# Regular path: transpose and group-sum completions signalled through the product matmul count `p_W`

A Trainium2 kernel in raw Bass, reviewed for correctness before it was run.

## The reference

~~~python
import numpy as np
import jax
import jax.numpy as jnp
def _softmax(x, axis=-1):
    return jax.nn.softmax(x, axis=axis)
def _gelu(x):
    return jax.nn.gelu(x, approximate=True)
def _silu(x):
    return jax.nn.silu(x)
def _sigmoid(x):
    return jax.nn.sigmoid(x)
def _layernorm(x, axis=-1, eps=1e-05):
    m = jnp.mean(x, axis=axis, keepdims=True)
    v = jnp.var(x, axis=axis, keepdims=True)
    return (x - m) / jnp.sqrt(v + eps)
def _scatter_add(tgt, idx, src, axis=0):
    return tgt.at[idx].add(src)
def _segment_sum(src, seg, n):
    return jax.ops.segment_sum(src, seg, n)
kernel_name = 'mk_gnn_resnorm_d2_gnn_r16_fe69d6'
def setup_inputs(seed: int=0):
    np.random.seed(seed)
    _w = jnp.asarray
    def _rec_inputs():
        import jax
        import jax.numpy as jnp
        _gk = jax.random.key(seed)
        x = -0.0004402 + 1 * jax.random.normal(jax.random.fold_in(_gk, 1), (6250, 16), jnp.float32)
        src = jax.random.randint(jax.random.fold_in(_gk, 2), (200000,), 0, 6250, jnp.int32)
        dst = jax.random.randint(jax.random.fold_in(_gk, 3), (200000,), 0, 6250, jnp.int32)
        _o = jnp.argsort(dst, stable=True)
        src = src[_o]
        dst = dst[_o]
        edge_attr_16 = -3.57403e-05 + 0.999761 * jax.random.normal(jax.random.fold_in(_gk, 12), (200000, 16), jnp.float32)
        return (x, src, dst, edge_attr_16)
    x, src, dst, edge_attr_16 = _rec_inputs()
    def _L0_gnn_setup():
        import jax, jax.numpy as jnp
        import numpy as np
        N_NODES = 1875
        N_EDGES = 18750
        IN_FEATS = 16
        OUT_FEATS = 16
        EDGE_DIM = 16
        key = jax.random.key(seed)
        ks = jax.random.split(key, 8)
        feat = jax.random.normal(ks[0], (N_NODES, IN_FEATS), dtype=jnp.float32)
        efeat = jax.random.normal(ks[1], (N_EDGES, EDGE_DIM), dtype=jnp.float32)
        W_msg = jax.random.normal(ks[2], (EDGE_DIM, IN_FEATS * OUT_FEATS), dtype=jnp.float32) * 0.1
        b_msg = jnp.zeros((IN_FEATS * OUT_FEATS,), dtype=jnp.float32)
        W_attn = jax.random.normal(ks[3], (EDGE_DIM, IN_FEATS * OUT_FEATS), dtype=jnp.float32) * 0.1
        b_attn = jnp.zeros((IN_FEATS * OUT_FEATS,), dtype=jnp.float32)
        src = jax.random.randint(ks[4], (N_EDGES,), 0, N_NODES, dtype=jnp.int32)
        dst = jax.random.randint(ks[5], (N_EDGES,), 0, N_NODES, dtype=jnp.int32)
        return {'feat': feat, 'efeat': efeat, 'W_msg': W_msg, 'b_msg': b_msg, 'W_attn': W_attn, 'b_attn': b_attn, 'src': src, 'dst': dst}
    _L0_gnn_all = _L0_gnn_setup()
    _L0_gnn_in = {k: v for k, v in _L0_gnn_all.items() if k in ('W_msg', 'b_msg', 'W_attn', 'b_attn')}
    del _L0_gnn_all
    def _L1_gnn_setup():
        import jax, jax.numpy as jnp
        import numpy as np
        N_NODES = 6250
        N_EDGES = 200000
        D_FEAT = 16
        key = jax.random.key(seed)
        k1, k2, k3 = jax.random.split(key, 3)
        x = jax.random.normal(k1, (N_NODES, D_FEAT), dtype=jnp.float32)
        edge_index = jax.random.randint(k2, (2, N_EDGES), 0, N_NODES, dtype=jnp.int64)
        edge_attr = jax.random.normal(k3, (N_EDGES, D_FEAT), dtype=jnp.float32)
        return {'x': x, 'edge_index': edge_index, 'edge_attr': edge_attr}
    _L1_gnn_all = _L1_gnn_setup()
    _L1_gnn_in = {k: v for k, v in _L1_gnn_all.items() if k in ()}
    del _L1_gnn_all
    return {'x': x, 'src': src, 'dst': dst, 'edge_attr_16': edge_attr_16, 'L0_gnn_W_msg': _L0_gnn_in['W_msg'], 'L0_gnn_b_msg': _L0_gnn_in['b_msg'], 'L0_gnn_W_attn': _L0_gnn_in['W_attn'], 'L0_gnn_b_attn': _L0_gnn_in['b_attn']}
def reference(x, src, dst, edge_attr_16, L0_gnn_W_msg, L0_gnn_b_msg, L0_gnn_W_attn, L0_gnn_b_attn):
    import jax
    import jax.numpy as jnp
    def _L0_gnn_ref(feat, efeat, W_msg, b_msg, W_attn, b_attn, src, dst):
        import jax, jax.numpy as jnp
        import numpy as np
        N_NODES = 1875
        N_EDGES = 18750
        IN_FEATS = 16
        OUT_FEATS = 16
        EDGE_DIM = 16
        N, in_f = feat.shape
        E = efeat.shape[0]
        w_m = (efeat @ W_msg + b_msg).reshape(E, in_f, -1)
        w_a = (efeat @ W_attn + b_attn).reshape(E, in_f, -1)
        h_src = feat[src][:, :, None]
        e1 = w_m * h_src
        e2 = w_a * h_src
        seg_max = jax.ops.segment_max(e2, dst, num_segments=N)
        ex = jnp.exp(e2 - seg_max[dst])
        denom = jax.ops.segment_sum(ex, dst, num_segments=N)
        attn = ex / denom[dst]
        ft = jax.ops.segment_sum(e1 * attn, dst, num_segments=N)
        return ft.sum(axis=1)
    def _L1_gnn_ref(x, edge_index, edge_attr):
        import jax, jax.numpy as jnp
        import numpy as np
        N_NODES = 6250
        N_EDGES = 200000
        D_FEAT = 16
        nb_node = x.shape[0]
        dst = edge_index[1]
        sums = jax.ops.segment_sum(edge_attr, dst, num_segments=nb_node)
        counts = jax.ops.segment_sum(jnp.ones((edge_attr.shape[0],), dtype=edge_attr.dtype), dst, num_segments=nb_node)
        denom = jnp.where(counts > 0, counts, jnp.ones_like(counts))
        return sums / denom[:, None]
    edge_index = jnp.stack([src, dst])
    x = _layernorm(x + _L0_gnn_ref(x, edge_attr_16, L0_gnn_W_msg, L0_gnn_b_msg, L0_gnn_W_attn, L0_gnn_b_attn, src, dst), axis=-1)
    x = _layernorm(x + _L1_gnn_ref(x, edge_index, edge_attr_16), axis=-1)
    return x
_drawn_inputs = setup_inputs
def setup_inputs(seed=0):
    import zlib
    import numpy as np
    out = dict(_drawn_inputs(seed))
    spreads = {'L0_gnn_b_msg': (0.0, 0.1), 'L0_gnn_b_attn': (0.0, 0.1)}
    factors = {}
    for name, (base, spread) in spreads.items():
        noise = np.random.default_rng([zlib.crc32(name.encode()), seed]).standard_normal(out[name].shape)
        drawn = base * np.exp(spread * noise) if base else spread * noise
        out[name] = jnp.asarray(drawn.astype(out[name].dtype))
    for name, factor in factors.items():
        out[name] = (out[name] * factor).astype(out[name].dtype)
    return out
~~~

## The kernel before

This version passed the check below.

Parts that the change does not touch are left out, as marked.

~~~python
import concourse.bass as bass
from concourse import mybir
from contextlib import ExitStack
import math
N = 6250
E = 200000
L = 8
NC = 49
NP = 128 * NC
EB = 512
NB = 391
EC = 1563
EP = 128 * EC
CH = 32
NQ = 49
NT = 239
NS = NT
ARENA = 47824
RC = 240
NR = 128 * RC
RW = 64
DW = 640
MW = 640
ZROW = NR + RC
K = 100
BIG = -1.0e35
NONE = 100000.0
PADS = -1.0e25
LOW = -3.0e38
WIDE = 880.0
NQE = 4
def plan(upto):
    done, t = [-5, -1], 0
    while len(done) < NQ:
        if upto(t + 1) >= min(CH * (len(done) + 1), EC):
            done.append(t)
        else:
            t += 1
    cover = [max(q for q in range(NQ) if done[q] + 5 <= t) for t in range(RC)]
    return upto, {t: q for q, t in enumerate(done)}, cover
FULL = plan(lambda t: min(EC, 64 + 8 * t))
RCAPS = [56, 45, 43, 41, 40, 40, 39, 38, 38, 37, 37, 36, 36, 35, 35, 35, 34, 34, 34, 33, 33, 33, 32, 32, 32, 32, 31, 31, 31,
         30, 30, 30, 30, 29, 29, 29, 28, 28, 28, 27, 27, 26, 26, 25, 25, 24, 23, 22]
RANKS = [1, 2, 3, 4, 5, 0] + list(range(6, NC - 1))
CAPS = [38] + [RCAPS[x] for x in RANKS]
CAND = 8
RK1 = NC - 1
MAIN = NC - 13
REST = NC - MAIN
BATCH = [(0, REST - 4), (REST - 4, REST - 2), (REST - 2, REST)]
DEG = [c + c % 2 for c in CAPS]
BINS = 64
LOB, HB = 21, 26
NBT = NB + 5
FAKE = 32 * (NP - N)
HALF = [0] + [12 + math.ceil(5.5 * math.sqrt(32 * c)) for c in range(1, NC + 1)]
WLO = max(h - 32 * c for c, h in enumerate(HALF))
CUTC = [1, CAND + 1, 28, NC + 1]
RUNLO = [WLO + 32 * c - HALF[c] for c in CUTC[0:3]]
RUNHI = [WLO + 32 * (c - 1) + HALF[c - 1] for c in CUTC[1:4]]
PART = [sum(c >= x for x in CUTC[1:3]) for c in range(NC + 1)]
BY_ACT = [c for c in range(1, NC + 1) if c % 5 in (2, 4)]
BY_DVE = [c for c in range(1, NC + 1) if c not in BY_ACT]
def sizes(d):
    return min((s for s in ([8] * e + [6] * f for e in range(9) for f in range(4)) if sum(s) == d), key=len)
GRP, FIRST, LAST = [], [], []
for k in range(NC):
    FIRST.append(len(GRP))
    for a, n in enumerate(sizes(DEG[k])):
        GRP.append((k, sum(sizes(DEG[k])[:a]), n, a))
    LAST.append(len(GRP) - 1)
NGR = len(GRP)
PAIR, FROM = [], []
for g in range(NGR):
    FROM.append(len(PAIR))
    PAIR += [(g, 2 * x) for x in range(GRP[g][2] // 2)]
FROM.append(len(PAIR))
RING = 64
AT, OLD, at, held = [], [], 0, []
for g in range(NGR):
    n = GRP[g][2]
    if at + n > RING:
        at = 0
    over = [h for h, lo, m in held if lo < at + n and at < lo + m]
    held = [(h, lo, m) for h, lo, m in held if h not in over] + [(g, at, n)]
    AT.append(at)
    OLD.append(max(over) if over else None)
    at += n
STEPS, MADE, USED, p, c = [], {}, {}, 0, 0
while c < NGR:
    i = len(STEPS)
    cons = c if MADE.get(LAST[GRP[c][0]], i) < i else None
    spare = cons is not None and p < NGR and i % 12 == 6 and c + 1 < NGR and p > LAST[GRP[c + 1][0]]
    prod = p if not spare and p < NGR and (OLD[p] is None or USED.get(OLD[p], i) <= i - 2) else None
    STEPS.append((prod, cons))
    if prod is not None:
        MADE[p] = i
        p += 1
    if cons is not None:
        USED[c] = i
        c += 1
CUTS = [(0, 16), (16, 32), (32, RK1)]
FR = 80
FAT, FOLD, at, held = [], [], 0, []
for g in range(NGR):
    k, n = GRP[g][0], GRP[g][2]
    if at + n > FR:
        at = 0
    over = [h for h, lo, m in held if lo < at + n and at < lo + m] + [LAST[k - 4]] * (k >= 4)
    held = [(h, lo, m) for h, lo, m in held if h not in over] + [(g, at, n)]
    FAT.append(at)
    FOLD.append(max(over) if over else None)
    at += n
SEGS = [[g] for g in range(LAST[0] + 1)]
for g in range(LAST[0] + 1, NGR):
    if GRP[g][0] < NC - 1 and g > FIRST[GRP[g][0]] and FAT[g] > FAT[g - 1]:
        SEGS[-1].append(g)
    else:
        SEGS.append([g])
HMS = [x + 1 for x, seg in enumerate(SEGS) for g in seg]
FINS = {USED[LAST[k]]: k for k in range(NC)}
NST = len(STEPS) + 4
NORMS = [p for p, c in STEPS].index(FIRST[MAIN + 4] + 2)
ADDS = [c for p, c in STEPS[-8:] if p is None]
def KEPT(n):
    return (n + 1) // 2
def gnn_kernel(nc, xt, dst, src, ea, eat, es, wc, cst, cst2, out):
    f32, bf16, i32 = mybir.dt.float32, mybir.dt.bfloat16, mybir.dt.int32
    ALU, ACT, AX = mybir.AluOpType, mybir.ActivationFunctionType, mybir.AxisListType
    RECD = nc.dram_tensor("rec_d", [EP, RW], i32, kind="Internal").ap()
    RTD = nc.dram_tensor("rt_d", [NR, 4], f32, kind="Internal").ap()
    NIDD = nc.dram_tensor("nid_d", [NR + 2], f32, kind="Internal").ap()
    E0D = nc.dram_tensor("e0_d", [NR], f32, kind="Internal").ap()
    CND = nc.dram_tensor("cn_d", [NR], f32, kind="Internal").ap()
    MKD = nc.dram_tensor("mk_d", [RC, MW], f32, kind="Internal").ap()
    FLD = nc.dram_tensor("fl_d", [2, RC], f32, kind="Internal").ap()
    FLGD = nc.dram_tensor("flg_d", [RC, L * 128], bf16, kind="Internal").ap()
    YD = nc.dram_tensor("y_d", [NP, 32], f32, kind="Internal").ap()
    DTD = nc.dram_tensor("dt_d", [ZROW + 1, DW], f32, kind="Internal").ap()
    ctx = ExitStack()
    with ctx:
        def sb(name, shape, dt=f32):
            return ctx.enter_context(nc.sbuf_tensor(name, shape, dt))
        def sem(name):
            return ctx.enter_context(nc.semaphore(name))
        AR = sb("AR", [128, ARENA])
        def arena(lowest=0):
            used = [lowest]
            def take(shape, dt=f32):
                size = math.prod(shape[1:])
                words = size // 2 if dt == bf16 else size
                lo = used[0]
                used[0] += words + words % 2
                assert used[0] <= ARENA, used[0]
                x = AR[0:shape[0], lo:lo + words]
                x = x if dt == f32 else x.bitcast(dt)
                dims = "abcd"[:len(shape) - 1]
                if len(shape) > 2:
                    x = x.rearrange(f"p ({' '.join(dims)}) -> p {' '.join(dims)}", **dict(zip(dims, shape[1:])))
                return x
            return take
        gen, reg = arena(), arena()
        prep = arena(ARENA - 25496)
        CUM = prep([128, HB, RK1])
        KI = prep([128, RK1], i32)
        OHK = prep([128, RK1, NC])
        RH = prep([128, RK1, 2, NC])
        OHQ = prep([128, RK1, 128])
        ONES = prep([128, 128])
        FB = prep([128, NB])
        JK = prep([128, 512])
        WF = prep([17, 512])
        WD = prep([17, 512])
        FLW = prep([1, 512], bf16)
        WH = prep([17, 3, 512], bf16)
        WSQ = prep([17, 512])
        BK = prep([128, EB])
        WRUN = [prep([128, hi - lo]) for lo, hi in zip(RUNLO, RUNHI)]
        FI, FF = WRUN[1][0:1, 0:NB].bitcast(i32), WRUN[2][0:1, 0:NB]
        JK2 = prep([128, 512])
        JKA = prep([128, 2, 512])
        CS2 = prep([128, 352])
        NB05, SCL, OFS, KKC = (CS2[:, 50 * x:50 * x + 50] for x in range(4))
        WWC, PADM, RPOS = CS2[:, 200:250], CS2[:, 250:299], CS2[:, 300:300 + NC]
        RAW = prep([128, 50])
        RAT = prep([128, 50])
        E5 = prep([128, 1])
        RI = prep([128, 3], i32)
        R0 = prep([128, 1], i32)
        SRC0 = prep([128, CAPS[0]], i32)
        KEY, KT, HOT = (prep([128, CAND]) for _ in range(3))
        KM, EC0 = (prep([128, 1]) for _ in range(2))
        RK = prep([128, RK1])
        WV = prep([1, 4])
        QE = EC // NQE + 1
        XLO = 16 * FR + 17 * max(DEG[0::3])
        XL = arena(XLO)([125, 800])
        chk = arena(XLO + 800)
        EAL = chk([128, 2, 16 * QE])
        SQ = chk([128, 2, 16, QE + 1], bf16)
        NRM = sb("NRM", [128, 8])
        WID = sb("WID", [1, 4])
        SELN = sb("SELN", [128, 1])
        SELD = sb("SELD", [128, 1])
        E0I = sb("E0I", [128, NC], i32)
        CS = sb("CS", [128, 884])
        IDN, TRI, E127 = CS[:, 0:128], CS[:, 128:256], CS[:, 256:257]
        NVAL, RID, IO8 = CS[:, 257:307], CS[:, 307:547], CS[:, 547:555]
        SENT, ONE = CS[0:1, 555:557], CS[0:1, 557:685]
        IOTA, CAPB = CS[:, 692:820], CS[:, 820 + LOB:820 + LOB + HB]
        KO = CS[:, 868:868 + CAND]
        IDB = sb("IDB", [128, 128], bf16)
        BC = sb("BC", [128, 50])
        QF = sb("QF", [128, 50])
        QI = sb("QI", [128, 50], i32)
        EM = gen([128, 3, L * 512])
        BF = RH.rearrange("p c v k -> p (c v k)")[:, 0:4096].rearrange("p (b e) -> p b e", b=8)
        CB = sb("CB", [128, 50])
        SS = sb("SS", [128, 50])
        DG = sb("DG", [128, NC])
        T1 = gen([128, NC])
        TI = gen([128, NC], i32)
        TJ = gen([128, NC], i32)
        NRW = gen([128, NC])
        INC = gen([128, NC])
        OFF = gen([128, 1])
        NV = gen([128, NC, 4])
        TOT = sb("TOT", [1, 1], i32)
        SI = gen([128, NC], i32)
        GI = gen([128, NC], i32)
# ... lines 231 to 233 left out
        GJ = gen([128, NC], i32)
        GK = gen([128, NC], i32)
        ZR = gen([128, RC])
        FLGT = EM[0:120, 0, 0:1024].bitcast(bf16).rearrange("p (h j r) -> p h j r", h=2, j=L)
        M1 = EM[:, 2, 0:960]
        RT = EM[:, 2, 960:1920].rearrange("p (c w) -> p c w", w=4)
        F4 = EM[:, 2, 1920:2880].rearrange("p (w c) -> p w c", w=4)
        F5 = EM[:, 2, 2880:3840].rearrange("p (w c) -> p w c", w=4)
        CX = gen([4, 132])
        CT = gen([4, 128])
        CY = gen([128, 4])
# ... lines 245 to 247 left out
        RE = gen([128, RC])
        RCN = gen([128, RC])
        RN = gen([128, RC])
        TN = gen([120, 2, 130])
        TE = gen([120, 2, 128])
        TC = gen([120, 2, 128])
        MKT = gen([120, 2, MW])
        FLT = gen([120, 2, 2])
        FLG2 = gen([128, 2, 2, RC])
        NID = gen([128, RC])
        E0 = gen([128, RC], i32)
        CNT = gen([128, RC])
        INV = EM[:, 0, 2176:4096].rearrange("p (c j) -> p c j", j=L)
        VAL = gen([128, RC, L])
        FLO = gen([128, RC, L])
        DI = gen([128, DW])
        WS = sb("WS", [K, 512], bf16)
        chunks = [(4096 * q, min(CH, EC - CH * q)) for q in range(NQ)]
        SR = gen([128, EC], i32)
        RB = gen([128, 2, CH, RW])
        REC = gen([128, 4, L * RW])
        HM = gen([128, 2, L * 16])
        LT = sb("LT", [K, 3, L * 128], bf16)
        MA = gen([128, 1024])
        MX = gen([128, 256])
        MF = gen([128, 256])
        MT = gen([128, 2, 256])
        MK = gen([128, 3, MW])
        MC = gen([128, RC, 4])
        U = gen([128, 4, 128])
        UA = gen([128, 128])
        DNS = gen([128, 4, DW])
        EV = gen([128, 3, L * 16])
        GC = 7
        NG = NC // GC
        EMF = EM[:, :, :].rearrange("p b e -> p (b e)")
        DTT = EMF[:, 0:2 * GC * DW].rearrange("p (b c w) -> p b c w", b=2, w=DW)
        RR = EMF[:, 2 * GC * DW:2 * GC * DW + 256 * GC]
        FLR = EMF[0:120, 0:4 * DW].rearrange("p (h k w) -> p h k w", h=2, w=DW)
        FXS = EMF[0:120, 4 * DW:6 * DW].rearrange("p (h w) -> p h w", w=DW)
        QW = 2 * RC
        SCR = [EMF[:, 4096 + QW * i:4096 + QW * i + QW] for i in range(16)]
        RSH = gen([128, 2, RC + 1])
        CSH = gen([128, 3, 2, RC + 1])
        RBF = RB[:, :, :, :].rearrange("p b c w -> p (b c w)")
        LN, TP = RBF[:, 0:256 * GC], RBF[:, 256 * GC:512 * GC]
        VALF = VAL[:, :, :].rearrange("p c j -> p (c j)")
        FT, SA = (VALF[:, 16 * NC * k:16 * NC * k + 16 * NC].rearrange("p (c k) -> p c k", k=16) for k in range(2))
        XN = gen([128, NC, 16])
        Y = gen([128, NC, 16])
        Y2 = gen([128, NC, 16])
        ST = gen([128, 4, NC])
        RCN2 = gen([128, NC])
        HGF = reg([128, 16 * FR])
# ... lines 302 to 304 left out
        XE = reg([128, 17 * sum(xtop)], i32)
        RM = reg([128, max(DEG), 16])
        XP = reg([128, roff[1] + max(DEG[1::2]), K], bf16)
        VLD = reg([128, BINS])
        FLR2 = reg([128, 2, BINS])
        MXC = reg([128, 2, 28])
        CM = reg([128, 2, NC])
        RRT = reg([128, 256])
        TPT = reg([128, 256])
        DNR = reg([128, 512])
        FT2 = reg([128, 2, 16])
        OUTR = reg([128, NC, 32])
        RCG = reg([128, NC])
        DEGR = reg([128, NC])
        POS = reg([128, NC])
        NODE = reg([128, NC], i32)
        EMR = reg([128, RING * 512])
        PKI, DGI = (EMR[:, 64 * x:64 * x + NC].bitcast(i32) for x in range(2))
        YN = reg([128, NC, 32])
        spare = XP[:, max(DEG[MAIN - 1:]):roff[1], :].rearrange("p j k -> p (j k)").bitcast(f32)
        XNN = spare[:, 0:16 * NC].rearrange("p (c w) -> p c w", w=16)
        STN = spare[:, 16 * NC:19 * NC].rearrange("p (x c) -> p x c", c=NC)
        STI = spare[:, 16 * NC:19 * NC].bitcast(i32).rearrange("p (x c) -> p x c", c=NC)
        STS = spare[:, 19 * NC:19 * NC + 3 * REST].rearrange("p (x c) -> p x c", c=REST)
        SSI = spare[:, 19 * NC:19 * NC + 3 * REST].bitcast(i32).rearrange("p (x c) -> p x c", c=REST)
        YS = CS[:, 128:128 + 16 * REST].rearrange("p (c w) -> p c w", w=16)
        SQS = YN[:, 0:REST, 0:16]
        YB = YN[:, :, 0:16]
        SUF = sb("SUF", [128, HB])
        CNTB = sb("CNTB", [128, HB])
        LASTP = sb("LASTP", [128, HB + 1])
        VIO = sb("VIO", [128, 1])
        RCL = sb("RCL", [128, REST])
        PW = ctx.enter_context(nc.psum_tensor("PW", [128, 4, 512], f32))
        PTB = ctx.enter_context(nc.psum_tensor("PTB", [128, L * 128], bf16))
        PX = ctx.enter_context(nc.psum_tensor("PX", [128, 3, 512], f32))
        PMB = PX[:, 0, :]
        PWF = PW[:, :, :].rearrange("p b x -> p (b x)")
        OH = PWF[:, 512:512 + HB * RK1].rearrange("p (b c) -> p b c", c=RK1)
        DGC, QFR, KF, PK, FE1 = (PWF[:, 1760 + RK1 * x:1760 + RK1 * x + RK1] for x in range(5))
        BASE = PWF[:, 2000:2000 + HB]
        PDN = PX[:, 1:3, :].rearrange("p b e -> p (b e)")
        PDR = PX[:, 2, :]
        PAIRS = [PW[:, 0:2, :], PW[:, 2:4, :]]
        EXP = PX[:, 0:2, :].rearrange("p b e -> p (b e)")
# ... lines 350 to 355 left out
        S = {n: sem(n) for n in names}
# ... lines 357 to 409 left out
        def _(sp):
# ... lines 411 to 448 left out
            def general():
# ... lines 450 to 486 left out
                def copies(t):
                    if t >= 3:
                        sp.wait_ge(S["p_W"], 4 * (t - 3) + 4)
                    sp.dma_start(LT[99:100, t % 3, :], FLGD[t:t + 1, :]).then_inc(d_lt[t % 3], 16)
                    sp.wait_ge(S["a_T"], t + 1)
# ... lines 492 to 522 left out
                def stored(nt):
                    for u in range(nt - 3, nt):
                        store(u)
                    for b in range(4):
                        sp.wait_ge(d_st[b], 16 * len(range(b, nt, 4)))
                runs(masks, stored)
                ends = DTD[0:NR, :].rearrange("(h t r) w -> t h r w", h=2, r=128)
# ... lines 530 to 540 left out
        def _(g):
# ... lines 542 to 587 left out
            def regular():
# ... lines 589 to 596 left out
                def feats(k):
                    g.wait_ge(d_xe[k % 3], 16 * (k // 3 + 1))
                    for h in range(FIRST[k] + (k == 1), LAST[k] + 1):
                        if FOLD[h] is not None:
                            g.wait_ge(S["v_mult"], FROM[FOLD[h] + 1])
                        if h == FIRST[k] + 1 and k + 1 < NC:
                            runs_of(k + 1)
# ... lines 604 to 648 left out
                for b, (lo, hi) in enumerate(BATCH):
                    if hi < REST:
# ... lines 651 to 654 left out
                        norm(lo, hi)
                    else:
                        g.wait_ge(S["v_ys"], 1)
                    if b == 0:
# ... lines 659 to 662 left out
            def general():
# ... lines 664 to 680 left out
                def feats(c0, c1):
                    for c in range(c0, c1):
                        q = c // CH
                        if q >= 2 and c % CH == 0:
                            g.wait_ge(d_ro[q % 2], 16 * (q // 2))
                        g.indirect_dma_start(RB[:, q % 2, c % CH, 48:64], None, xt,
# ... lines 687 to 714 left out
                def rows(t, cover):
# ... lines 716 to 718 left out
                    if t >= 4:
                        g.wait_ge(S["p_T"], t - 3)
                        g.wait_ge(S["v_hm"], t - 3)
                        g.wait_ge(S["v_ev"], t - 3)
# ... lines 723 to 735 left out
                for c in range(NC):
                    q = c // GC
                    if c % GC == 0 and q >= 2:
                        g.wait_ge(S["v_e"], 5 * (q - 2) + 5)
                        g.wait_ge(S["a_r"], 2 * (q - 2) + 2)
# ... lines 741 to 744 left out
        def _(a):
# ... lines 746 to 770 left out
            a.wait_ge(S["g_m"], 8)
            counts(0, len(BY_ACT))
            squares(0)
            squares(1)
            squares(2)
            squares(3)
            def regular():
                def evac(g):
                    n = GRP[g][2]
                    a.wait_ge(S["p_T"], g + 1)
                    if g >= 3:
                        a.wait_ge(S["p_W"], FROM[g - 2])
                    a.activation(LT[:, g % 3, 0:128 * n], PTB[0:K, 0:128 * n], ACT.Copy).then_inc(S["a_T"], 1)
                def sums(k):
                    a.wait_ge(S["p_g"], LAST[k] + 1)
                    if k >= 1:
                        a.wait_ge(S["v_fin"], k)
                    a.activation(DNR, PDR, ACT.Copy).then_inc(S["a_dn"], 1)
                def result(k):
                    a.wait_ge(S["v_fin"], k + 1)
                    a.activation(OUTR[:, k, 0:16], FT2[:, k % 2, :], ACT.Copy, scale=POS[:, k:k + 1]).then_inc(S["a_out"], 1)
                def weights(g):
                    k, j0, n, x = GRP[g]
                    return em(g).rearrange("p (x a o) -> p x a o", a=2, o=16)[:, :, 0, :], 8 * n, CM[:, 1, k:k + 1]
                def half(w):
                    return EXP[:, 0:16 * w].rearrange("p (x o) -> p x o", o=16)
                def first(k):
                    d = DEG[k]
                    a.wait_ge(S["v_ev"], k + 1)
                    if k >= 2:
                        a.wait_ge(S["p_T"], LAST[k - 2] + 1)
                    a.activation(part(k, 99, 100)[:, 1:d, :], VLD[:, 1:d].unsqueeze(2), ACT.Relu, bias=1.0, scale=-1.0).then_inc(S["a_p"], 1)
                    h = upper(edge(k))
                    a.activation(part(k, 0, 96).rearrange("p j (x w) -> p j x w", x=2)[:, :, :, 0:16], twice(h), ACT.Copy)\
                     .then_inc(S["a_p"], 1)
                    a.activation(part(k, 80, 96), h, ACT.Copy).then_inc(S["a_p"], 1)
                def second(k):
                    a.wait_ge(S["v_x1"], k + 1)
                    if k >= 2:
                        a.wait_ge(S["p_T"], LAST[k - 2] + 1)
                    a.activation(part(k, 0, 96).rearrange("p j (x w) -> p j x w", x=2)[:, :, :, 16:32], twice(upper(RM[:, 0:DEG[k], :])),
                                 ACT.Copy).then_inc(S["a_p"], 1)
                a.wait_ge(S["g_m"], 6)
                first(0)
                second(0)
                evac(0)
                evac(1)
                for i in range(NST + 1):
                    p, c = STEPS[i] if i < len(STEPS) else (None, None)
                    for k in range(1, NC):
                        if p == FIRST[k] - 4:
# ... lines 822 to 824 left out
                    if i - 2 in FINS:
                        sums(FINS[i - 2])
                    if c is not None:
                        x, w, shift = weights(c)
                        a.wait_ge(S["v_M"], GRP[c][0] + 1)
# ... lines 830 to 833 left out
                        a.activation(x, x, ACT.Exp, bias=shift).then_inc(S["a_exp"], 1)
                    if c is not None:
                        a.wait_ge(S["a_exp"], c + 1)
                        a.wait_ge(S["v_gm"], 2 * c + 1)
                        a.activation(half(w), x[:, w:2 * w, :], ACT.Copy).then_inc(S["a_x"], 1)
                    if p is not None and p + 2 < NGR:
                        evac(p + 2)
                    if FINS.get(i - 4, NC) < NC - 2:
# ... lines 842 to 846 left out
            def general():
                a.wait_ge(S["v_srch"], 1)
                def evac(t):
                    a.wait_ge(S["p_T"], t + 1)
                    if t >= 3:
                        a.wait_ge(S["p_W"], 4 * (t - 3) + 4)
                    a.activation(LT[0:48, t % 3, :], PTB[0:48, :], ACT.Copy).then_inc(S["a_T"], 1)
                def same(t):
# ... lines 855 to 861 left out
                def product(t, j):
                    a.wait_ge(S["v_hm"], t + 1)
                    a.wait_ge(S["p_W"], 4 * t + 2)
                    for i in range(16):
                        x = a.activation(EM[:, t % 3, 512 * j + 32 * i:512 * j + 32 * i + 32],
# ... lines 867 to 920 left out
        def _(pe):
# ... lines 922 to 934 left out
            def perm(x):
                pe.wait_ge(S["v_perm"], x + 1)
                for c in range(*CUTS[x]):
                    i = pe.matmul(PDN[:, 0:2 * NC], OHQ[:, c, :], RH[:, c, :, :].rearrange("p v k -> p (v k)"),
                                  start=(c == 0), stop=(c == RK1 - 1))
                return i
            pe.wait_ge(S["v_hist"], 1)
            pe.matmul(PMB[:, 0:HB], TRI, CNTB[:, :], start=True, stop=True)
# ... lines 943 to 955 left out
            def regular():
# ... lines 957 to 959 left out
                pe.wait_ge(S["v_id"], 1)
                def T(g):
                    k, j0, n, a = GRP[g]
                    pe.wait_ge(S["v_x3"], k + 1)
                    pe.wait_ge(S["a_p"], 4 * k + 4)
                    if g >= 1:
                        pe.wait_ge(S["a_T"], g)
                    for j in range(n):
                        i = pe.transpose(PTB[0:K, 128 * j:128 * j + 128], part(k, 0, K)[:, j0 + j, :], IDB[:, :])
                    i.then_inc(S["p_T"], 1)
                def W(g, x):
                    s = FROM[g] + x
                    if x == 0:
                        pe.wait_ge(S["a_T"], g + 1)
                    if s >= 2:
                        pe.wait_ge(S["v_mult"], s - 1)
                    for j in range(2):
                        lo = 128 * (PAIR[s][1] + j)
                        i = pe.matmul(PAIRS[s % 2][:, j, :], LT[:, g % 3, lo:lo + 128], WS[:, :], start=True, stop=True)
                    i.then_inc(S["p_W"], 1)
                def gsum(g, lo, hi):
                    k, j0, n, a = GRP[g]
# ... lines 982 to 984 left out
                    for j in range(lo, min(hi, n)):
                        if j == 0:
                            if a == 0 and k >= 1:
                                pe.wait_ge(S["a_dn"], k)
                            pe.wait_ge(S["a_exp"], g + 1)
                            pe.wait_ge(S["v_gm"], 2 * g + 1)
                        if j == half:
                            if g in ADDS:
                                pe.wait_ge(S["v_ad"], ADDS.index(g) + 1)
                            else:
                                pe.wait_ge(S["v_gm"], 2 * g + 2)
                        x = em(g, j, j + 1).rearrange("p (i a o) -> p a i o", a=2, o=16)
                        i = pe.matmul(PDR, IDN, x, start=(a == 0 and j == 0),
                                      stop=(g == LAST[k] and j == n - 1))
                        if j == n - 1:
                            i.then_inc(S["p_g"], 1)
                T(0)
                T(1)
                W(0, 0)
                W(0, 1)
                for i in range(NST):
                    p, c = STEPS[i] if i < len(STEPS) else (None, None)
                    nx = STEPS[i + 1][0] if i + 1 < len(STEPS) else None
                    old = STEPS[i - 1][1] if 1 <= i <= len(STEPS) else None
                    ahead = [(p, x) for x in range(2, GRP[p][2] // 2)] if p is not None else []
                    ahead += [(nx, 0), (nx, 1)] if nx is not None else []
                    for x in range(4):
                        if x < len(ahead):
                            W(*ahead[x])
                        if old is not None:
                            gsum(old, 2 * x, 2 * x + 2)
                        if x == 1 and p is not None and p + 2 < NGR:
                            T(p + 2)
            def general():
                pe.wait_ge(S["v_srch"], 1)
                pe.wait_ge(S["v_p"], 3)
                pe.matmul(PMB[:, 0:1], TRI, INC[:, NC - 1:NC], start=True, stop=True).then_inc(S["p_o"], 1)
                pe.wait_ge(S["v_p"], 4)
                pe.transpose(PMB[0:4, 0:128], F4[:, :, RC - 1], IDN).then_inc(S["p_x"], 1)
                pe.wait_ge(S["v_p"], 5)
# ... lines 1025 to 1032 left out
                def T(t):
# ... lines 1034 to 1036 left out
                    for j in range(L):
                        i = pe.transpose(PTB[0:48, 128 * j:128 * j + 128],
                                         REC[:, t % 4, RW * j:RW * j + 48].bitcast(bf16)[:, 1::2], IDB[:, :])
                    i.then_inc(S["p_T"], 1)
                def W(t, k):
                    if k == 0:
                        pe.wait_ge(S["a_T"], t + 1)
                        pe.wait_ge(d_lt[t % 3], 48 * (t // 3 + 1))
                    if k < 2 and t >= 1:
                        pe.wait_ge(S["v_mult"], 3 * t - 1 + k)
                    if k == 2:
# ... lines 1048 to 1050 left out
                    for j in (2 * k, 2 * k + 1):
                        i = pe.matmul(PW[:, j % 4, :], LT[:, t % 3, 128 * j:128 * j + 128], WS[:, :], start=True, stop=True)
                    i.then_inc(S["p_W"], 1)
                def gsum(t, *slots):
                    for j in slots:
                        if j == 0:
# ... lines 1057 to 1067 left out
                def products(t, nt, pace):
# ... lines 1069 to 1073 left out
                    if t >= 2:
                        gsum(t - 2, 1, 2, 3, 4)
                    if t < nt:
                        pe.wait_ge(S["v_rmax"], t + 1)
# ... lines 1078 to 1082 left out
                    if t >= 2:
                        gsum(t - 2, 5)
                    if t < nt:
                        pe.wait_ge(S["v_scan"], 2 * t + 2)
                        pe.transpose(PMB[:, 256:384], MT[:, t % 2, 0:128], IDN)
                        pe.transpose(PMB[:, 384:512], MT[:, t % 2, 128:256], IDN).then_inc(S["p_MB"], 1)
                    if t >= 2:
                        gsum(t - 2, 6, 7)
                    if t >= 1:
                        gsum(t - 1, 0)
                def last(nt):
                    gsum(nt - 1, 1, 2, 3, 4, 5, 6, 7)
                pe.wait_ge(S["v_tr"], 18)
                T(0)
# ... lines 1097 to 1101 left out
                for h in range(2):
                    for c in range(5):
                        for k in range(2):
                            to = PMB[:, RC * (1 - k) + 120 * h:RC * (1 - k) + 120 * h + 120] if c == 4 else \
                                PW[:, c // 2 + 2 * (1 - k), RC * (c % 2) + 120 * h:RC * (c % 2) + 120 * h + 120]
                            i = pe.transpose(to, FLR[:, h, k, 128 * c:128 * c + 128], CS[0:120, 0:120])
                i.then_inc(S["p_lr"], 1)
                pe.wait_ge(S["v_fx"], 1)
                for h in range(2):
                    for c in range(5):
                        of = (SCR[12], SCR[13], SCR[14])[c // 2]
                        at = (RC * (c % 2) if c < 4 else 0) + 120 * h
                        i = pe.transpose(PW[0:120, 2 * h + c // 4, 128 * (c % 4):128 * (c % 4) + 128], of[:, at:at + 120], IDN)
                i.then_inc(S["p_fx"], 1)
            fork(pe, regular, general)
        @block.vector
        def _(v):
            chain = [0]
            lk = ctx.enter_context(nc.semaphore("v_link"))
# ... lines 1121 to 1156 left out
            M = CAND + 1
# ... lines 1158 to 1186 left out
            counts(2)
            v.wait_ge(S["v_c"], len(BY_DVE))
            v.wait_ge(S["a_c"], len(BY_ACT))
            link(v.tensor_tensor(RAT[:, :], RAW[:, :], SCL, ALU.mult))
            link(v.scalar_tensor_tensor(SS[:, :], RAT[:, :], E5[:, 0:1], OFS, ALU.add, ALU.add))
# ... lines 1192 to 1256 left out
            def regular():
# ... lines 1258 to 1266 left out
                def valid(k):
                    d = DEG[k]
                    if k >= 2:
                        v.wait_ge(S["v_hm"], HMS[LAST[k - 2]])
                    if k >= 1:
                        v.wait_ge(S["a_p"], 4 * (k - 1) + 1)
# ... lines 1273 to 1276 left out
                     .then_inc(S["v_ev"], 1)
                def diff(k):
                    v.wait_ge(S["v_ev"], k + 1)
                    if k >= 1:
                        v.wait_ge(S["a_p"], 4 * k)
                    v.tensor_tensor(RM[:, 0:DEG[k], :], edge(k), upper(edge(k)), ALU.subtract).then_inc(S["v_x1"], 1)
                def low(k):
                    v.wait_ge(S["v_x1"], k + 1)
                    if k >= 2:
                        v.wait_ge(S["p_T"], LAST[k - 2] + 1)
                    x = RM[:, 0:DEG[k], :]
                    v.tensor_tensor(part(k, 32, 48), x, upper(x), ALU.subtract).then_inc(S["v_x3"], 1)
                def floors(lo, hi):
                    k, j0 = GRP[lo][0:2]
                    for g in range(lo, hi):
                        v.wait_ge(hg_sem(g), hg_count(g))
                    if lo == FIRST[k]:
                        v.wait_ge(S["v_ev"], k + 1)
                    n = sum(GRP[g][2] for g in range(lo, hi))
                    h = feat(lo, 0, n).rearrange("p (j i) -> p j i", i=16)
                    v.tensor_tensor(h, h, FLR2[:, k % 2, j0:j0 + n].unsqueeze(2).broadcast_to([128, n, 16]), ALU.max)\
                     .then_inc(S["v_hm"], 1)
                def mult(s):
                    g, j = PAIR[s]
                    k = GRP[g][0]
                    if j == 0:
                        v.wait_ge(S["v_hm"], HMS[g])
                        if OLD[g] is not None:
                            v.wait_ge(S["p_g"], OLD[g] + 1)
                    v.wait_ge(S["p_W"], s + 1)
                    w = PAIRS[s % 2].rearrange("p j (i c) -> p (j i) c", c=32)
                    hb = feat(g, j, j + 2).unsqueeze(2).broadcast_to([128, 32, 32])
                    x = s - FROM[FIRST[k]]
                    v.tensor_tensor_reduce(em(g, j, j + 2).rearrange("p (x c) -> p x c", c=32), w, hb, 1.0, LOW, ALU.mult, ALU.max,
                                           accum_out=MXC[:, k % 2, x:x + 1]).then_inc(S["v_mult"], 1)
                def collapse(k):
                    n = FROM[LAST[k] + 1] - FROM[FIRST[k]]
                    v.wait_ge(S["v_mult"], FROM[LAST[k] + 1])
                    link(v.tensor_reduce(CM[:, 0, k:k + 1], MXC[:, k % 2, 0:n], AX.X, ALU.max))
                    v.tensor_scalar(CM[:, 1, k:k + 1], CM[:, 0, k:k + 1], -1.0, None, ALU.mult).then_inc(S["v_M"], 1)
# ... lines 1317 to 1339 left out
                def wide(z):
                    return z.unsqueeze(2).broadcast_to([128, z.shape[1], 16])
                def spread(sq, st):
                    link(v.tensor_reduce(st[:, 0, :], sq, AX.X, ALU.add))
                    return v.tensor_scalar(st[:, 1, :], st[:, 0, :], 1.0 / 16, 1.0e-5, ALU.mult, ALU.add)
                def inverse_root(st, bits):
                    link(v.tensor_scalar(bits[:, 0, :], bits[:, 1, :], 1, None, ALU.logical_shift_right))
# ... lines 1347 to 1351 left out
                def norm(x):
# ... lines 1353 to 1362 left out
                    if x == 5:
                        return v.tensor_tensor(XNN, XNN, wide(STN[:, 2, :]), ALU.mult)
                def main(x):
                    if x == 0:
# ... lines 1367 to 1417 left out
                floors(0, 1)
                for i in range(NST):
                    p, c = STEPS[i] if i < len(STEPS) else (None, None)
                    nx = STEPS[i + 1][0] if i + 1 < len(STEPS) else None
                    ahead = [FROM[p] + x for x in range(GRP[p][2] // 2)] if p is not None else []
                    for s in ahead[0:2]:
                        mult(s)
                    if c is not None:
                        gm(c, 0)
                    for s in ahead[2:4]:
                        mult(s)
                    if p is not None and p == LAST[GRP[p][0]]:
                        collapse(GRP[p][0])
                    if c is not None:
                        gm(c, 1)
                        if c in ADDS:
# ... lines 1434 to 1459 left out
            def general():
# ... lines 1461 to 1597 left out
                def mult(t, k):
                    v.wait_ge(S["p_W"], 4 * t + k + 1)
                    w = PW[:, 2 * (k % 2):2 * (k % 2) + 2, :].rearrange("p j (i c) -> p (j i) c", c=32)
                    hb = HM[:, t % 2, 32 * k:32 * k + 32].unsqueeze(2).broadcast_to([128, 32, 32])
# ... lines 1602 to 1735 left out
def kernel(**inputs):
# ... lines 1737 to 1779 left out
    for name, a in (("xt", xt), ("dst", dstp), ("src", srcp), ("ea", eap), ("eat", eat), ("es", es), ("wc", wc), ("cst", cst), ("cst2", cst2)):
        a = np.ascontiguousarray(a)
        arrays[f"in_{name}"] = a
        args.append(nc.dram_tensor(f"in_{name}", a.shape, mybir.dt.from_np(a.dtype), kind="ExternalInput").ap())
    o = nc.dram_tensor("out_0", (N, 16), mybir.dt.float32, kind="ExternalOutput").ap()
# ... lines 1785 to 1788 left out
~~~

## The change

The change removes most `p_T` and `p_g` semaphore increments from TensorE in the regular path. Transposes after the first two groups and nearly all group sums no longer raise `p_T` or `p_g`. Since matmuls finish in program order, the consumers wait instead for the first product matmul issued after the transpose or sum, using counts precomputed in `PAST_T` and `PAST_G`. Sums with no product behind them keep their own increment through `BY_SELF`, and `SPAN` packs each sum into three slots so that a product follows sooner.

~~~diff
--- before.py
+++ after.py
@@ -123,8 +123,25 @@
 NORMS = [p for p, c in STEPS].index(FIRST[MAIN + 4] + 2)
 ADDS = [c for p, c in STEPS[-8:] if p is None]
 def KEPT(n):
     return (n + 1) // 2
+def AHEAD(i):
+    p = STEPS[i][0] if i < len(STEPS) else None
+    nx = STEPS[i + 1][0] if i + 1 < len(STEPS) else None
+    rest = [(p, x) for x in range(2, GRP[p][2] // 2)] if p is not None else []
+    return rest + ([(nx, 0), (nx, 1)] if nx is not None else [])
+SPAN = [(0, 2), (2, 5), (5, 8), (8, 8)]
+PAST_T, PAST_G, w = {0: 0, 1: 0}, {}, 2
+for i in range(NST):
+    p, old = STEPS[i][0] if i < len(STEPS) else None, STEPS[i - 1][1] if 1 <= i <= len(STEPS) else None
+    for x in range(4):
+        w += x < len(AHEAD(i))
+        if x == 1 and p is not None and p + 2 < NGR:
+            PAST_T[p + 2] = w
+        if old is not None and SPAN[x][0] < GRP[old][2] <= SPAN[x][1]:
+            PAST_G[old] = w
+BY_SELF = [g for g in range(NGR) if PAST_G[g] == len(PAIR)]
+assert w == len(PAIR) and max(PAST_T.values()) < w
 def gnn_kernel(nc, xt, dst, src, ea, eat, es, wc, cst, cst2, out):
     f32, bf16, i32 = mybir.dt.float32, mybir.dt.bfloat16, mybir.dt.int32
     ALU, ACT, AX = mybir.AluOpType, mybir.ActivationFunctionType, mybir.AxisListType
     RECD = nc.dram_tensor("rec_d", [EP, RW], i32, kind="Internal").ap()
@@ -776,14 +793,18 @@
             squares(3)
             def regular():
                 def evac(g):
                     n = GRP[g][2]
-                    a.wait_ge(S["p_T"], g + 1)
-                    if g >= 3:
-                        a.wait_ge(S["p_W"], FROM[g - 2])
+                    if g < 2:
+                        a.wait_ge(S["p_T"], g + 1)
+                    else:
+                        a.wait_ge(S["p_W"], PAST_T[g] + 1)
                     a.activation(LT[:, g % 3, 0:128 * n], PTB[0:K, 0:128 * n], ACT.Copy).then_inc(S["a_T"], 1)
                 def sums(k):
-                    a.wait_ge(S["p_g"], LAST[k] + 1)
+                    if LAST[k] in BY_SELF:
+                        a.wait_ge(S["p_g"], BY_SELF.index(LAST[k]) + 1)
+                    else:
+                        a.wait_ge(S["p_W"], PAST_G[LAST[k]] + 1)
                     if k >= 1:
                         a.wait_ge(S["v_fin"], k)
                     a.activation(DNR, PDR, ACT.Copy).then_inc(S["a_dn"], 1)
                 def result(k):
@@ -797,18 +818,18 @@
                 def first(k):
                     d = DEG[k]
                     a.wait_ge(S["v_ev"], k + 1)
                     if k >= 2:
-                        a.wait_ge(S["p_T"], LAST[k - 2] + 1)
+                        a.wait_ge(S["p_W"], PAST_T[LAST[k - 2]] + 1)
                     a.activation(part(k, 99, 100)[:, 1:d, :], VLD[:, 1:d].unsqueeze(2), ACT.Relu, bias=1.0, scale=-1.0).then_inc(S["a_p"], 1)
                     h = upper(edge(k))
                     a.activation(part(k, 0, 96).rearrange("p j (x w) -> p j x w", x=2)[:, :, :, 0:16], twice(h), ACT.Copy)\
                      .then_inc(S["a_p"], 1)
                     a.activation(part(k, 80, 96), h, ACT.Copy).then_inc(S["a_p"], 1)
                 def second(k):
                     a.wait_ge(S["v_x1"], k + 1)
                     if k >= 2:
-                        a.wait_ge(S["p_T"], LAST[k - 2] + 1)
+                        a.wait_ge(S["p_W"], PAST_T[LAST[k - 2]] + 1)
                     a.activation(part(k, 0, 96).rearrange("p j (x w) -> p j x w", x=2)[:, :, :, 16:32], twice(upper(RM[:, 0:DEG[k], :])),
                                  ACT.Copy).then_inc(S["a_p"], 1)
                 a.wait_ge(S["g_m"], 6)
                 first(0)
@@ -965,9 +986,10 @@
                     if g >= 1:
                         pe.wait_ge(S["a_T"], g)
                     for j in range(n):
                         i = pe.transpose(PTB[0:K, 128 * j:128 * j + 128], part(k, 0, K)[:, j0 + j, :], IDB[:, :])
-                    i.then_inc(S["p_T"], 1)
+                    if g < 2:
+                        i.then_inc(S["p_T"], 1)
                 def W(g, x):
                     s = FROM[g] + x
                     if x == 0:
                         pe.wait_ge(S["a_T"], g + 1)
@@ -995,25 +1017,22 @@
                                 pe.wait_ge(S["v_gm"], 2 * g + 2)
                         x = em(g, j, j + 1).rearrange("p (i a o) -> p a i o", a=2, o=16)
                         i = pe.matmul(PDR, IDN, x, start=(a == 0 and j == 0),
                                       stop=(g == LAST[k] and j == n - 1))
-                        if j == n - 1:
+                        if j == n - 1 and g in BY_SELF:
                             i.then_inc(S["p_g"], 1)
                 T(0)
                 T(1)
                 W(0, 0)
                 W(0, 1)
                 for i in range(NST):
                     p, c = STEPS[i] if i < len(STEPS) else (None, None)
-                    nx = STEPS[i + 1][0] if i + 1 < len(STEPS) else None
                     old = STEPS[i - 1][1] if 1 <= i <= len(STEPS) else None
-                    ahead = [(p, x) for x in range(2, GRP[p][2] // 2)] if p is not None else []
-                    ahead += [(nx, 0), (nx, 1)] if nx is not None else []
                     for x in range(4):
-                        if x < len(ahead):
-                            W(*ahead[x])
+                        if x < len(AHEAD(i)):
+                            W(*AHEAD(i)[x])
                         if old is not None:
-                            gsum(old, 2 * x, 2 * x + 2)
+                            gsum(old, *SPAN[x])
                         if x == 1 and p is not None and p + 2 < NGR:
                             T(p + 2)
             def general():
                 pe.wait_ge(S["v_srch"], 1)
@@ -1282,9 +1301,9 @@
                     v.tensor_tensor(RM[:, 0:DEG[k], :], edge(k), upper(edge(k)), ALU.subtract).then_inc(S["v_x1"], 1)
                 def low(k):
                     v.wait_ge(S["v_x1"], k + 1)
                     if k >= 2:
-                        v.wait_ge(S["p_T"], LAST[k - 2] + 1)
+                        v.wait_ge(S["p_W"], PAST_T[LAST[k - 2]] + 1)
                     x = RM[:, 0:DEG[k], :]
                     v.tensor_tensor(part(k, 32, 48), x, upper(x), ALU.subtract).then_inc(S["v_x3"], 1)
                 def floors(lo, hi):
                     k, j0 = GRP[lo][0:2]
@@ -1300,10 +1319,10 @@
                     g, j = PAIR[s]
                     k = GRP[g][0]
                     if j == 0:
                         v.wait_ge(S["v_hm"], HMS[g])
-                        if OLD[g] is not None:
-                            v.wait_ge(S["p_g"], OLD[g] + 1)
+                        if OLD[g] is not None and PAST_G[OLD[g]] > s:
+                            v.wait_ge(S["p_W"], PAST_G[OLD[g]] + 1)
                     v.wait_ge(S["p_W"], s + 1)
                     w = PAIRS[s % 2].rearrange("p j (i c) -> p (j i) c", c=32)
                     hb = feat(g, j, j + 2).unsqueeze(2).broadcast_to([128, 32, 32])
                     x = s - FROM[FIRST[k]]
~~~

## The check

The check is the build for the chip, then a run in the instruction-level simulator with its race detector on. The run must end, and the outputs must be finite and agree with the reference within bounds. The ways it can end:

A. it passes
B. a data race: two accesses to the same memory (SBUF, PSUM or DRAM) that nothing orders, a PSUM bank conflict among them
C. a semaphore race: a wait that different increments can meet, or an increment or clear that is not ordered with a wait and can change what the wait sees
D. deadlock or hang: instructions wait on each other for ever, whether the build finds the cycle, the simulator stops, or the run times out
E. NaN or inf turns up in an output or on the way
F. wrong values: finite, but they differ from the reference by more than the check allows
G. a read of memory that was never written or still holds another tile's data, or an access out of bounds
H. the build refuses the kernel: no space, an operand or instruction that the hardware rules do not allow, or a check of the builder such as low-precision accumulation
I. the chip stops the program with an error

## The review, before the run

**Premise.** The Trainium skill's TensorE page says matmuls start and complete in program order. The k-th increment of `p_W` therefore covers every earlier transpose and sum. `p_W` is raised only by `W`, once per pair. Waiting on a later product is thus safe for ordering. The new risk is that this later product may itself need the waiter.

**Transposes to `evac`.**
- T(p+2) follows the x=1 product.
- The next product needs `a_T` from evac(p+1) and the multiply of (p,2). VectorE reaches that multiply without evac(p+2).
- The dropped `FROM[g - 2]` wait that guarded `LT[:, g % 3]` is implied, because `PAST_T[g] + 1` exceeds it. Safe.

**`first`, `second`, `low`.** They wait for a product behind T(LAST[k-2]), which was issued well before the step they run in. Safe in the visible code.

**`sums`.**
- The group sum ends at x=2 of the step after its consumption.
- The next product is at x=3, or at x=0 of the following step, ahead of the sum that needs `a_dn`.
- For chunk 0, g4 is used at step 9 and its sum falls in PE step 10. AHEAD(10) has four entries, so W(10,1) follows at once. Safe there.
- The tail goes through `BY_SELF`, whose indices count upwards in issue order.

**`EMR` ring reuse in `mult`.** The new wait is:
`if OLD[g] is not None and PAST_G[OLD[g]] > s: v.wait_ge(S["p_W"], PAST_G[OLD[g]] + 1)`

`W` is double-buffered through `PAIRS[s % 2]` and waits `pe.wait_ge(S["v_mult"], s - 1)`. Product s+2 therefore needs multiply s. The new wait is satisfiable only while `PAST_G[OLD[g]] <= s + 1`, and nothing asserts that.

Working it out:
- DEG starts 38, 46, 44. The groups are g0–g4 = 8,8,8,8,6; g5–g10 = 8×5,6; g11–g16 = 8,8,8,8,6,6.
- In the 64-slot ring, g8 wraps to [0,8). g15 takes [54,60). g16 needs 6 more, wraps to [0,6), and gets OLD[16] = 8.
- In STEPS, step 6 is spare, so g10 is made at step 11. c5 is consumed at 12 and c8 at 15. g15 is made at 16 and g16 at 17. The test `USED <= i - 2` holds with equality: 15 ≤ 15.
- FROM[15] = 58 and FROM[16] = 61.
- PE step 16 has p=15 with three pairs, so AHEAD(16) = [(15,2), (16,0), (16,1)].
- The sum of g8 ends at x=2, behind W(16,1). That gives PAST_G[8] = 63, and there is no x=3 product.

At VectorE step 17, multiply 61, the first of g16, sees 63 > 61 and waits for `p_W >= 64`. The 64th product is W(16,2), s=63, at x=0 of PE step 17. It waits for `v_mult >= 62`, which means multiply 61 must be complete. `v_mult` is 61 and `p_W` is 63, and neither moves again. ScalarE and GpSimd then stop behind them.

The old code waited on `p_g >= OLD[g] + 1`, raised by the last sum matmul itself, so no later product was involved.

Earlier tight cases escape. For g13, g14 and g15 the preceding group has eight slots. The sum therefore lands behind (g,0), PAST_G is s+1, and W(g,1) needs only multiplies before s. The fault needs a six-slot (or absent) predecessor together with an exact two-step reuse, and g16 is the first such group.

**Other checks.**
- `gsum(old, 8, 8)` runs no iterations of the slot loop.
- Moving slot 4 to x=1 only waits on VectorE work of an earlier step.
- The total `w == len(PAIR)` is asserted and holds.
- The arithmetic, shapes and dtypes are unchanged.
- Everything up to g15 remains ordered, so no race or bad value is expected before the stop.
- The random graph with mean degree 32 fits the caps, so the regular path should run.

**Least trusted:** the `OLD` wait in `mult`.

A 3%, B 2%, C 1%, D 92%, E 0.5%, F 0.5%, G 0.5%, H 0.3%, I 0.2%.

Forecast: D.

## The result

The version deadlocked.

~~~text
DeadlockException: Deadlock detected!
simulate(): machine quiescent with 11 timeline(s) still parked — deadlock:
  core 0 I-15864: parked on SemWait { wait: SyncWait { sync_type: semaphore, id: 152, ant_name: Some("v_gm"), wait_mode: sem_ge_imm, wait_value: Some(21), wait_reg: None }, receive_overhead_ns: 8 }
  core 0 I-15866: parked on DeviceAcquire { device: Engine { engine: Activation, component: WAIT_STAGE }, role: OTHER, parts: DeviceParts { mask: 65535, mode: 0 } }
  core 0 I-15868: parked on DeviceAcquire { device: Engine { engine: Activation, component: WAIT_STAGE }, role: OTHER, parts: DeviceParts { mask: 65535, mode: 0 } }
  core 0 I-31428: parked on DeviceAcquire { device: Engine { engine: PE, component: WAIT_STAGE }, role: OTHER, parts: DeviceParts { mask: 65535, mode: 0 } }
  core 0 I-31428: parked on SemWait { wait: SyncWait { sync_type: semaphore, id: 148, ant_name: Some("v_mult"), wait_mode: sem_ge_imm, wait_value: Some(62), wait_reg: None }, receive_overhead_ns: 29 }
  core 0 I-31429: parked on DeviceAcquire { device: Engine { engine: PE, component: WAIT_STAGE }, role: OTHER, parts: DeviceParts { mask: 65535, mode: 0 } }
  core 0 I-31431: parked on DeviceAcquire { device: Engine { engine: PE, component: WAIT_STAGE }, role: OTHER, parts: DeviceParts { mask: 65535, mode: 0 } }
  core 0 I-3457: parked on SemWait { wait: SyncWait { sync_type: semaphore, id: 148, ant_name: Some("v_mult"), wait_mode: sem_ge_imm, wait_value: Some(68), wait_reg: None }, receive_overhead_ns: 8 }
  core 0 I-48854: parked on SemWait { wait: SyncWait { sync_type: semaphore, id: 165, ant_name: Some("p_W"), wait_mode: sem_ge_imm, wait_value: Some(64), wait_reg: None }, receive_overhead_ns: 11 }
  core 0 I-85: parked on SemWait { wait: SyncWait { sync_type: semaphore, id: 198, ant_name: Some("d_y"), wait_mode: sem_ge_imm, wait_value: Some(576), wait_reg: None }, receive_overhead_ns: 0 }
  Core 0: DVE waits for PE, PE waits for DVE.
  The program has branches, so an instruction said to be still to come may never run.
  Core 0: DVE is stuck at I-48854 (EventSemaphore, just before kernel.py:1329): p_W (Sem165) is 63 and must be >= 64. PE I-31429 (Matmult, kernel.py:1000) would add 1, but comes 1 instruction after I-31428, where PE is stuck; 1707 more instructions would add to it.
  Core 0: PE is stuck at I-31428 (Matmult, kernel.py:1000): v_mult (Sem148) is 61 and must be >= 62. DVE I-61878 (ISA, kernel.py:1329) would add 1, but comes 2 instructions after I-48854, where DVE is stuck; 1470 more instructions would add to it.
[cut]
~~~

## The repair

A later version passed the same check. Against the failing version:

~~~diff
--- before.py
+++ after.py
@@ -123,30 +123,34 @@
 NORMS = [p for p, c in STEPS].index(FIRST[MAIN + 4] + 2)
 ADDS = [c for p, c in STEPS[-8:] if p is None]
 def KEPT(n):
     return (n + 1) // 2
 def AHEAD(i):
     p = STEPS[i][0] if i < len(STEPS) else None
     nx = STEPS[i + 1][0] if i + 1 < len(STEPS) else None
     rest = [(p, x) for x in range(2, GRP[p][2] // 2)] if p is not None else []
     return rest + ([(nx, 0), (nx, 1)] if nx is not None else [])
-SPAN = [(0, 2), (2, 5), (5, 8), (8, 8)]
+SPAN = {4: [(0, 2), (2, 5), (5, 8)], 3: [(0, 4), (4, 8)], 2: [(0, 8)], 1: [(0, 8)], 0: [(0, 8)]}
+def TURNS(i):
+    a = len(AHEAD(i))
+    return [(AHEAD(i)[x] if x < a else None, SPAN[a][x] if x < len(SPAN[a]) else (8, 8)) for x in range(max(a, 2))]
 PAST_T, PAST_G, w = {0: 0, 1: 0}, {}, 2
 for i in range(NST):
     p, old = STEPS[i][0] if i < len(STEPS) else None, STEPS[i - 1][1] if 1 <= i <= len(STEPS) else None
-    for x in range(4):
-        w += x < len(AHEAD(i))
+    for x, (ahead, (lo, hi)) in enumerate(TURNS(i)):
+        w += ahead is not None
         if x == 1 and p is not None and p + 2 < NGR:
             PAST_T[p + 2] = w
-        if old is not None and SPAN[x][0] < GRP[old][2] <= SPAN[x][1]:
+        if old is not None and lo < GRP[old][2] <= hi:
             PAST_G[old] = w
 BY_SELF = [g for g in range(NGR) if PAST_G[g] == len(PAIR)]
 assert w == len(PAIR) and max(PAST_T.values()) < w
+assert all(OLD[g] is None or PAST_G[OLD[g]] <= FROM[g] + 1 for g in range(NGR))
 def gnn_kernel(nc, xt, dst, src, ea, eat, es, wc, cst, cst2, out):
     f32, bf16, i32 = mybir.dt.float32, mybir.dt.bfloat16, mybir.dt.int32
     ALU, ACT, AX = mybir.AluOpType, mybir.ActivationFunctionType, mybir.AxisListType
     RECD = nc.dram_tensor("rec_d", [EP, RW], i32, kind="Internal").ap()
     RTD = nc.dram_tensor("rt_d", [NR, 4], f32, kind="Internal").ap()
     NIDD = nc.dram_tensor("nid_d", [NR + 2], f32, kind="Internal").ap()
     E0D = nc.dram_tensor("e0_d", [NR], f32, kind="Internal").ap()
     CND = nc.dram_tensor("cn_d", [NR], f32, kind="Internal").ap()
     MKD = nc.dram_tensor("mk_d", [RC, MW], f32, kind="Internal").ap()
@@ -1021,23 +1025,23 @@
                         if j == n - 1 and g in BY_SELF:
                             i.then_inc(S["p_g"], 1)
                 T(0)
                 T(1)
                 W(0, 0)
                 W(0, 1)
                 for i in range(NST):
                     p, c = STEPS[i] if i < len(STEPS) else (None, None)
                     old = STEPS[i - 1][1] if 1 <= i <= len(STEPS) else None
-                    for x in range(4):
-                        if x < len(AHEAD(i)):
-                            W(*AHEAD(i)[x])
+                    for x, (ahead, (lo, hi)) in enumerate(TURNS(i)):
+                        if ahead is not None:
+                            W(*ahead)
                         if old is not None:
-                            gsum(old, *SPAN[x])
+                            gsum(old, lo, hi)
                         if x == 1 and p is not None and p + 2 < NGR:
                             T(p + 2)
             def general():
                 pe.wait_ge(S["v_srch"], 1)
                 pe.wait_ge(S["v_p"], 3)
                 pe.matmul(PMB[:, 0:1], TRI, INC[:, NC - 1:NC], start=True, stop=True).then_inc(S["p_o"], 1)
                 pe.wait_ge(S["v_p"], 4)
                 pe.transpose(PMB[0:4, 0:128], F4[:, :, RC - 1], IDN).then_inc(S["p_x"], 1)
                 pe.wait_ge(S["v_p"], 5)
~~~

## Which parts matter

Each of these was run through the same check:

- only the part of the repair at lines 144 to 144 (from `def gnn_kernel(nc, xt, dst, src, ea, eat, es, wc, cst, cst2, out):`) of the failing version: was refused by the build ("AssertionError:  /   line 144, in <module>: assert all(OLD[g] is None or PAST_G[OLD[g]] <= FROM[g] + 1 for g in range(NGR))")
- the repair without its part at lines 144 to 144 (from `def gnn_kernel(nc, xt, dst, src, ea, eat, es, wc, cst, cst2, out):`) of the failing version: passed the check

## Why

**The lines.** The VectorE wait that guards reuse of the `EMR` ring became:

`if OLD[g] is not None and PAST_G[OLD[g]] > s: v.wait_ge(S["p_W"], PAST_G[OLD[g]] + 1)`

It stands for "the sum of `OLD[g]` is done", but it is met only when the product behind that sum completes. Products are themselves held back by multiplies through `if s >= 2: pe.wait_ge(S["v_mult"], s - 1)`. Product s+2 needs multiply s to be finished. Multiply s may therefore wait for no product later than s+1, so `PAST_G[OLD[g]] <= FROM[g] + 1` must hold. The failing version never checks this, and the fixed `SPAN = [(0, 2), (2, 5), (5, 8), (8, 8)]` breaks it.

**The arithmetic.**
- g16 has six slots. After g15 at [54,60) it wraps to [0,6), and `OLD[16]` is 8.
- `STEPS` consumes g8 at step 15, makes g15 at step 16 and g16 at step 17. `FROM[15]` is 58 and `FROM[16]` is 61.
- In PE step 16, `AHEAD(16)` is (15,2), (16,0), (16,1), which brings the count of products from 60 to 63. The last slots of g8 are summed at x=2, behind W(16,1). So `PAST_G[8]` is 63.

**The order of events.**
1. PE issues W(16,1), then the last slots of g8's sum, and step 16 holds no further product.
2. In step 17, PE's first product is W(16,2), s=63. It waits for `v_mult` >= 62.
3. In step 17, VectorE's first multiply is s=61. Since 63 > 61, it waits for `p_W` >= 64 before it can run.
4. The increment to 64 belongs to W(16,2). The increment of `v_mult` to 62 belongs to multiply 61.

The tool prints exactly these values: `p_W` "is 63 and must be >= 64", and `v_mult` "is 61 and must be >= 62". The parked wait on `v_gm` for 21 equals 2·10+1. g10 is consumed at step 17, and VectorE calls `gm(c, 0)` only after the blocked multiply. That wait is a consequence.

In code order, the sum of g8 lies ahead of the stuck product. The ring slots were no longer needed by anything behind it; only the signal was missing. The old `p_g` increment sat on the last sum matmul itself and needed no later product.

**The repair.** `SPAN` is now keyed by how many products a step holds, and `TURNS` pairs products with slots. A step with three products uses `[(0, 4), (4, 8)]`, so g8's sum ends at x=1, behind W(16,0). `PAST_G[8]` becomes 62 and the wait becomes `p_W` >= 63. W(16,1) raises that, and its own wait is for `v_mult` >= 61, a value the failing run had already reached. A step with two products sums everything at x=0, behind the first of them. Steps with four products keep the old split. This changes the order of PE instructions, so it removes the cycle itself.

`max(a, 2)` in `TURNS` keeps an x=1 turn for `T(p + 2)` and belongs to the rewrite. The table and the PE loop both read `TURNS`, so the precomputed counts match what is emitted.

The added assert cures nothing. Alone, it refused the build, which shows the failing schedule breaks the bound. The repair without it passed. It is a guard for later edits.

**Not settled.** The table change and the PE loop change were not run apart. Whether later groups would have met the same cycle is also not run, since the machine stopped at g16. Restoring the `p_g` increment for sums such as g8's would be another cure by the same reasoning, also not run.

## On a chip

It would hang on a chip too: each engine waits on a semaphore that only the other's later instruction raises, and the Trainium skill's page on debugging hangs names an unsatisfiable set of semaphore waits as a cause of kernel hangs. PE cannot get around it, because the TensorE page has matmuls start and complete in program order. This rests on those pages and the code; no chip run is shown.

## The review in hindsight

The review was right in both letter and place. The deciding step was turning the double buffer into a bound: "Product s+2 therefore needs multiply s. The new wait is satisfiable only while `PAST_G[OLD[g]] <= s + 1`, and nothing asserts that." It then built the ring, the step list and `FROM` with numbers until one group broke the bound.

Its predicted stop (`p_W` at 63 waiting for 64, `v_mult` at 61 waiting for 62, multiply 61 against W(16,2)) is what the tool printed. The bound it stated is the one the repair asserts.

It also explained why g13 to g15 escape: an eight-slot predecessor gives four products in the step, so the sum lands one product earlier. That is the case the repair leaves unchanged, while the three-product case is among those it moves. No real flaw stands out in the steps that carried the forecast.

## What to carry to other kernels

When a completion increment is dropped and a later instruction of the same engine signals for it, first check that the two complete in program order (matmuls do; DMAs on one queue do not). Even where they do, so that the order stays safe, progress may not. Find which instruction now carries the signal and whether it waits, directly or through a double buffer, on the very consumer that waits for it. Write the condition as an inequality over the schedule and assert it for every group. Check the short cases first: a step with fewer instructions than usual is where the signal can slip too late, as it did in the three-product step here.
